# adaLN block: decayed linear attention, then top-2 mixture of experts

A Trainium2 kernel in raw Bass, and a series of changes to it. Each change is traced through the code, then its result is given.

The attention phase walks 32 groups of 512 tokens, and in each group eight head pairs, as a software pipeline: `unit(T, u, ahead)` gives the pair on which each stage works in step (T, u). PE projects `q` into `Q` and `k` into `K`, both PSUM banks that small dense jobs share, then forms scores, chunk updates `U` and outputs `NUM`. VectorE's `chain` turns the `U` of eight 64-token chunks into states in `s_mid` and carries the last one to the next group through the two-slot `carry`; ScalarE copies and exponentiates, GpSimd scales queries and normalises, and SP issues the printed loads and stores. The expert phase adds weighted expert outputs group by group while it routes the next group and normalises the one after. Counting semaphores, compared with unit or group numbers, order accesses across and within the engines.

## The inputs

The reference program's inputs, by name, type and shape:

~~~text
L0_attn_x: float32 [8, 2048, 256]
L0_attn_Wq: float32 [256, 1024]
L0_attn_Wk: float32 [256, 1024]
L0_attn_Wv: float32 [256, 1024]
L0_attn_Wo: float32 [1024, 256]
L0_attn_Wa: float32 [256, 16]
L0_attn_ba: float32 [16]
L0_ffn_gate_W: float32 [256, 8]
L0_ffn_gate_b: float32 [8]
L0_ffn_expert_W: float32 [8, 256, 256]
L0_ffn_expert_b: float32 [8, 256]
L0_c: float32 [8, 256]
L0_wmod: float32 [256, 1536]
~~~

## The kernel

This version passes the check below. Parts that the changes do not touch are left out, as marked.

~~~python
import concourse.bass as bass
from concourse import mybir
from contextlib import ExitStack
F32 = mybir.dt.float32
F32R = mybir.dt.float32r
ALU = mybir.AluOpType
ACT = mybir.ActivationFunctionType
AX_X = mybir.AxisListType.X
BATCH, SEQ, D = 8, 2048, 256
HEADS, DH = 16, 64
P_DIM = HEADS * DH
EXPERTS = 8
LN_EPS = 1e-5
DEN_EPS = 1e-6
DECAY_BIAS_SHIFT = 2.0
SCORE_EPS, W_THRES = 1e-4, 0.1
TOP_K = 2
GATE_FLOOR = 0.25
CH = 128
CK = 64
SLICE = CH // 4
NCH = 4
GT = CH * NCH
NCK = GT // CK
NG = BATCH * SEQ // GT
GPB = SEQ // GT
KT = D // 128
PAIRS = HEADS // 2
PT = P_DIM // 128
VW = DH + 1
LO = 32
ROWS_B = 64
def after(eng, sem, count):
    if isinstance(count, int) and count <= 0:
        return
    eng.wait_ge(sem, count)
def exists(T):
    return not isinstance(T, int) or 0 <= T < NG
def leads(T):
    return isinstance(T, int) and T == -1
def unit(T, u, ahead):
    Tn, p = (T, u + ahead) if u + ahead < PAIRS else (T + 1, u + ahead - PAIRS)
    return Tn, p, Tn * PAIRS + p
DENSE_JOBS = {(0, 0): ("h", 1, 0), (0, 1): ("wo", -1, 1), (1, 0): ("v", 0, 6), (1, 1): ("v", 0, 7), (2, 0): ("v", 1, 0),
# ... lines 45 to 75 left out
def adaln_block(nc, x, Wq, Wk, Wv, Wo, Wa, ba, gate_W, gate_b, expert_W, expert_b, c, wmod, out):
    tokens = x.rearrange("b (g c p) d -> (b g) p c d", p=CH, c=NCH)
    out_tokens = out.rearrange("b (g c p) d -> (b g) p c d", p=CH, c=NCH)
    x1_dram = nc.dram_tensor("x1_dram", [NG, CH, NCH, D], F32, kind="Internal").ap()
    rows_dram = nc.dram_tensor("rows_dram", [2, 2, PAIRS, 2, GT], F32, kind="Internal").ap()
    gates_dram = nc.dram_tensor("gates_dram", [2, BATCH, D], F32, kind="Internal").ap()
    with ExitStack() as keep:
        mod = keep.enter_context(nc.sbuf_tensor("mod", [128, 4, KT, BATCH], F32))
        ident = keep.enter_context(nc.sbuf_tensor("ident", [128, 128], F32))
        def psum(name, shape):
            return keep.enter_context(nc.psum_tensor(name, shape, F32))
# ... lines 87 to 90 left out
def attention_phase(nc, tokens, Wq, Wk, Wv, Wo, Wa, ba, c, wmod, x1_dram, gates_dram, rows_dram, mod, ident, bank):
    with ExitStack() as ctx:
        def sb(name, shape, dt=F32):
            return ctx.enter_context(nc.sbuf_tensor(name, shape, dt))
        def sem(name):
            return ctx.enter_context(nc.semaphore(name))
# ... lines 97 to 136 left out
        kd_sb = sb("kd_sb", [128, NCH, 128])
        s_mid = sb("s_mid", [128, 2, NCK - 1, VW])
        carry = sb("carry", [128, 2, PAIRS, VW])
        den = sb("den", [128, 2, NCH])
# ... lines 141 to 145 left out
        Q, K, SCORES, EXTRA, NUM = bank[0][:, :], bank[1][:, :], *bank[2:]
        U_ODD, U_EVEN = EXTRA[:, 0, :], EXTRA[:, 1, :]
        KTR, S = SCORES[:, :, 0:GT // 2], SCORES[:, :, GT // 2:GT]
        HT = [K, SCORES[:, 1, :]]
        MODS, GATES = [NUM[:, 1, :], SCORES[:, 0, :]], NUM[:, 0, :]
        KTR_S = SCORES[:, :, :].rearrange("p h (x t i) -> p h x t i", x=2, t=NCH)
        U = [(U_EVEN, U_ODD)[ch % 2][:, ch // 2 * VW:(ch // 2 + 1) * VW] for ch in range(NCK)]
        def o_bank(u):
            return SCORES[:, 0, :] if u else K
        wmod_loaded = [sem(f"wmod_loaded{i}") for i in range(2)]; small_loaded = sem("small_loaded"); w_loaded = [sem(f"w_loaded{i}") for i in range(5)]
        hi_split = sem("hi_split"); lo_split = sem("lo_split")
        consts_ready = sem("consts_ready"); ones_ready = sem("ones_ready"); fills = sem("fills")
        silu_e = sem("silu_e"); silu_step = sem("silu_step"); silu_ps = sem("silu_ps"); siluT_ready = sem("siluT_ready")
        mod_ps = sem("mod_ps"); mod_ready = sem("mod_ready"); gates_step = sem("gates_step")
        gates_stored = sem("gates_stored"); ga_loaded = sem("ga_loaded"); ba_ready = sem("ba_ready")
        x_loaded = sem("x_loaded"); res_loaded = sem("res_loaded"); x1_stored = sem("x1_stored")
        ln_step = sem("ln_step"); var_ready = sem("var_ready"); rstd_ready = sem("rstd_ready"); xn_ready = sem("xn_ready")
        hT_ps = sem("hT_ps"); h32_ready = sem("h32_ready"); h_hi_ready = sem("h_hi_ready"); h_lo_ready = sem("h_lo_ready")
        z_ps = sem("z_ps"); zb_ready = sem("zb_ready"); z_exp = sem("z_exp"); a_step = sem("a_step"); a_ready = sem("a_ready")
        arow_ps = sem("arow_ps"); a_row_ready = sem("a_row_ready"); lam_row_ready = sem("lam_row_ready")
        rows_stored = sem("rows_stored"); rows_seen = sem("rows_seen"); a_loaded = [sem(f"a_loaded{i}") for i in range(2)]; lam_loaded = [sem(f"lam_loaded{i}") for i in range(2)]
        v_ps = sem("v_ps"); v_ready = sem("v_ready")
        wo_ps = sem("wo_ps"); wo_scaled = sem("wo_scaled"); x1_ready = sem("x1_ready")
        stats_seen = sem("stats_seen"); norm_seen = sem("norm_seen"); inputs_seen = sem("inputs_seen")
        q_ps = sem("q_ps"); q_exp = sem("q_exp"); q_neg = sem("q_neg"); q_ready = sem("q_ready")
        k_ps = sem("k_ps"); k_exp = sem("k_exp"); k_neg = sem("k_neg"); k_ready = sem("k_ready")
        decay_ready = sem("decay_ready"); qs_ready = sem("qs_ready")
        s_ps = sem("s_ps"); p_ready = sem("p_ready")
        kd_ready = sem("kd_ready")
        u_ps = sem("u_ps"); eye_ready = sem("eye_ready"); state_step = sem("state_step")
        inter_ps = sem("inter_ps"); num_ps = sem("num_ps"); den_step = sem("den_step"); o_ready = sem("o_ready")
        oT_ps = sem("oT_ps"); oT32_ready = sem("oT32_ready"); oT_hi_ready = sem("oT_hi_ready"); oT_lo_ready = sem("oT_lo_ready")
        def wide(t, dims):
            return t.rearrange(f"p {dims} -> p ({dims})")
        v_flat = wide(v_sb[:, :, :, :], "c h v")
        p_flat = wide(p_sb[:, :, :, :, :], "a h t i")
        qk_flat, qs_flat, res_flat = qk_sb[:, CK:CK + 2 * GT], wide(qs_sb[:, :, :], "a n"), wide(x_res[:, :, :], "c d")
        wmod_part = [[p_flat[:, 0:3 * D], qk_flat[:, 0:3 * D]], [qs_flat[:, 0:3 * D], res_flat[:, 0:3 * D]]]
        W = KT * P_DIM
        WV, WK, WQ, WO0, WO1 = range(5)
        def kept(t, raw):
            return [(wide(t[:, i * (t.shape[1] // len(raw)):(i + 1) * (t.shape[1] // len(raw)), :], "k n"), r) for i, r in enumerate(raw)]
        ga_flat = wide(ga[:, :, :], "b d")
        big_w = [(w_hi["wv"], w_lo["wv"], [v_flat[:, 0:W]]), (w_hi["wk"], w_lo["wk"], [v_flat[:, W:2 * W]]),
                 (w_hi["wq"], w_lo["wq"], [ga_flat]),
                 (wo_hi[:, 0:PT // 2, :], wo_lo[:, 0:PT // 2, :], [res_flat]),
                 (wo_hi[:, PT // 2:, :], wo_lo[:, PT // 2:, :], [qs_flat])]
        LOADS = [8, 1, 1, 1, 1]
        SPLIT_AT = {0: (WQ,), 4: (WO0, WO1)}
        SMALL = 3
        MOD_A = 4
        ROW_STORES = 7
        SECTION = [0, 1, 3, 4]
        def place(hd, ch):
            m = (ch - hd) % NCK
            return m % 2, m // 2
        def v_col(p, hd):
            return p // 4 * 8 + hd * 4 + p % 4
        block = ctx.enter_context(nc.Block())
        @block.sync
        def _(sp):
            wm = wmod.rearrange("(k p) n -> p k n", p=128)
            sp.dma_start(c_sb, c).then_inc(small_loaded, 16)
            sp.dma_start(ba_raw[:, :], ba.partition_broadcast(128)).then_inc(small_loaded, 16)
            sp.dma_start(wa[:, :, :], Wa.rearrange("(k p) n -> p k n", p=128)).then_inc(small_loaded, 16)
            sp.dma_start(x_in[:, :, :], tokens[0]).then_inc(x_loaded, 16)
            def load_mods(half):
# ... lines 213 to 215 left out
            def load_weight(n, src):
                raws = big_w[n][2]
                rows = src.shape[0] // len(raws)
                for i, raw in enumerate(raws):
                    sp.dma_start(raw.rearrange("p (k n) -> p k n", n=src.shape[1]),
                                 src[i * rows:(i + 1) * rows].rearrange("(k p) n -> p k n", p=128)).then_inc(w_loaded[n], 16)
            wv_heads = Wv.rearrange("(k p) (b q h d) -> k b h p q d", p=128, b=2, q=PAIRS // 2, h=2)
            for kt in range(KT):
                for half in range(2):
                    for hd in range(2):
                        at = kt * P_DIM + (half * 2 + hd) * (P_DIM // 4)
                        sp.dma_start(big_w[WV][2][0][:, at:at + P_DIM // 4].rearrange("p (q d) -> p q d", d=DH),
                                     wv_heads[kt, half, hd]).then_inc(w_loaded[WV], 16)
            load_weight(WK, Wk)
            load_mods(1)
            load_weight(WQ, Wq)
            sp.wait_ge(mod_ps, 2)
            load_weight(WO0, Wo[0:P_DIM // 2])
            load_weight(WO1, Wo[P_DIM // 2:])
            sp.wait_ge(gates_step, 4)
            sp.dma_start(gates_dram.rearrange("s b d -> b s d"), gates).then_inc(gates_stored, 16)
            sp.wait_ge(gates_stored, 16)
            sp.wait_ge(lo_split, WQ + 1)
            sp.dma_start(ga[:, :, :], gates_dram[0].partition_broadcast(128)).then_inc(ga_loaded, 16)
            def store_rows(T, sT):
                dst = rows_dram[sT, 0].rearrange("q f (h t i) -> h f q t i", h=2, t=NCH)
                sp.wait_ge(a_row_ready, T + 1)
                src = [a_row[hd * PAIRS:(hd + 1) * PAIRS, :].rearrange("r (t f i) -> r t f i", f=2, i=CK) for hd in range(2)]
                sp.dma_start(dst[0, 0], src[0][:, :, 0, :]).then_inc(rows_stored, 16)
                sp.dma_start(dst[0, 1], src[0][:, :, 1, :]).then_inc(rows_stored, 16)
                sp.dma_start(dst[1, 0], src[1][:, :, 1, :]).then_inc(rows_stored, 16)
                sp.dma_start(dst[1, 1, :, 0:NCH - 1, :], src[1][:, 1:NCH, 0, :]).then_inc(rows_stored, 16)
                sp.dma_start(dst[1, 1, :, NCH - 1, :], src[1][:, 0, 0, :]).then_inc(rows_stored, 16)
                sp.wait_ge(lam_row_ready, T + 1)
                for hd in range(2):
                    sp.dma_start(rows_dram[sT, 1, :, hd, :], lam_row[hd * PAIRS:(hd + 1) * PAIRS, :]).then_inc(rows_stored, 16)
                sp.wait_ge(rows_stored, (T + 1) * 16 * ROW_STORES)
                sp.sem_inc(rows_seen)
            def step(T, place_in_batch, u):
                s = place_in_batch % 2
                Tb, pb, b = unit(T, u, 2)
                Tn, pn, n4 = unit(T, u, 4)
                sn = s if u + 4 < PAIRS else 1 - s
                if u == 1 and exists(T - 1):
                    after(sp, x1_ready, T * 2)
                    sp.dma_start(x1_dram[bass.ds(T - 1, 1)].rearrange("g p c d -> (g p) c d"), x_res[:, :, :])\
                      .then_inc(x1_stored, 16)
                if u == 1 and exists(T):
                    if isinstance(T, int) and T == 0:
                        sp.wait_ge(lo_split, WO0 + 1)
                    after(sp, x1_stored, T * 16)
                    sp.dma_start(x_res[:, :, :], tokens[bass.ds(T, 1)].rearrange("g p c d -> (g p) c d"))\
                      .then_inc(res_loaded, 16)
                if u == 1 and exists(T + 2):
                    sp.wait_ge(xn_ready, T + 2)
                    sp.dma_start(x_in[:, :, :], tokens[bass.ds(T + 2, 1)].rearrange("g p c d -> (g p) c d"))\
                      .then_inc(x_loaded, 16)
                if u == 4 and exists(T + 1):
                    store_rows(T + 1, 1 - s)
                if exists(Tn):
                    slot = pn % 2
                    if exists(Tb):
                        sp.wait_ge(decay_ready, b + 1)
                    for half in range(2):
                        sp.dma_start(a_bc[slot][half * CK:(half + 1) * CK, :], rows_dram[sn, 0, pn, half].partition_broadcast(CK))\
                          .then_inc(a_loaded[slot], 16)
                    if exists(Tb):
                        sp.wait_ge(state_step, (b + 1) * NCK)
                        sp.wait_ge(qs_ready, b + 1)
                    for hd in range(2):
                        sp.dma_start(lam_bc[slot][hd * DH:(hd + 1) * DH, :], rows_dram[sn, 1, pn, hd].partition_broadcast(DH))\
                          .then_inc(lam_loaded[slot], 16)
# ... lines 288 to 292 left out
        def _(pool):
# ... lines 294 to 307 left out
            pool.memset(eye8[:, :, :], 0.0).then_inc(fills, 1)
            pool.memset(first[:, :], 0.0).then_inc(fills, 1)
            pool.memset(later[:, :], 1.0).then_inc(fills, 1)
            pool.memset(half_neg[:, :], -0.5).then_inc(consts_ready, 1)
# ... lines 312 to 321 left out
            pool.wait_ge(consts_ready, 4)
            pool.tensor_copy(eye, eye8[:, 0, :]).then_inc(eye_ready, 1)
            reciprocal_deviation(0)
            ln_apply(0, range(NCH))
# ... lines 326 to 330 left out
            def add_residual(T, j):
# ... lines 332 to 334 left out
                rows = x_res[:, 2 * j:2 * j + 2, :]
                pool.tensor_tensor(rows, rows, xo[:, :, :], ALU.add).then_inc(x1_ready, 1)
            def step(T, place_in_batch, u):
                s = place_in_batch % 2
                n = T * PAIRS + u
                Ta, pa, a = unit(T, u, 3)
                na = pa % 2
                if u == 0 and exists(T - 1):
                    add_residual(T - 1, 0)
                if exists(T - 1) and (u == 1 or (u == 0 and not exists(T))):
                    add_residual(T - 1, 1)
                if exists(Ta):
                    if isinstance(Ta, int) and a == 0:
                        pool.wait_ge(lo_split, WO1 + 1)
                    pool.wait_ge(lam_loaded[na], (Ta * (PAIRS // 2) + pa // 2 + 1) * 32)
                    after(pool, inter_ps, a - 1)
                    pool.wait_ge(q_ready, a + 1)
                    pool.tensor_tensor(qs_sb[:, na, :], lam_bc[na][:, :], q_sb, ALU.mult).then_inc(qs_ready, 1)
                if u == 0 and exists(T + 1):
                    for kt in range(KT):
                        h_low(T + 1, 1 - s, kt)
                if exists(T):
                    pool.wait_ge(oT32_ready, n + 1)
                    pool.wait_ge(oT_hi_ready, n + 1)
                    pool.tensor_tensor(oT_lo[:, u, :], oT32[:, :], oT_hi[:, u, :].bitcast(F32), ALU.subtract).then_inc(oT_lo_ready, 1)
                if u == 6 and exists(T + 2):
                    reciprocal_deviation(T + 2)
                    ln_apply(T + 2, (0, 1))
                if u == 7 and exists(T + 2):
                    ln_apply(T + 2, (2, 3))
                if leads(T) and u == 4:
                    pool.wait_ge(lo_split, WK + 1)
                    pool.memset(v_sb[:, :, :, DH:VW], 1.0).then_inc(ones_ready, 1)
            attention_steps(pool, step)
        @block.scalar
        def _(act):
            act.wait_ge(small_loaded, 16 * SMALL)
            act.activation(c_e, c_sb, ACT.Exp, scale=-1.0).then_inc(silu_e, 1)
            def split_weight(n):
                hi, _, raws = big_w[n]
                act.wait_ge(w_loaded[n], 16 * LOADS[n])
                for part, raw in kept(hi, raws):
                    ins = act.activation(part, raw, ACT.Copy)
# ... lines 378 to 380 left out
            def v_out(T, half, t):
                act.wait_ge(v_ps, T * 8 + half * NCH + t + 1)
                hs = half * (HEADS // 2)
                act.activation(v_sb[:, t, hs:hs + HEADS // 2, 0:DH],
                               (Q if half == 1 and t == 3 else K)[:, :].rearrange("p (h d) -> p h d", d=DH), ACT.Copy).then_inc(v_ready, 1)
            def h_out(T, s):
                act.wait_ge(hT_ps, T * 2 + 2)
# ... lines 388 to 406 left out
            def exp_of_negative(a, x, t, x_ps, x_neg, x_exp):
# ... lines 408 to 410 left out
                act.activation(t, t, ACT.Exp, scale=-1.0).then_inc(x_exp, 1)
            def step(T, place_in_batch, u):
                s = place_in_batch % 2
                n = T * PAIRS + u
                Ta, _, a = unit(T, u, 3)
                if exists(Ta):
                    exp_of_negative(a, K, k_sb, k_ps, k_neg, k_exp)
                    after(act, qs_ready, a)
                    exp_of_negative(a, Q, q_sb, q_ps, q_neg, q_exp)
                def output_copies():
                    if exists(T):
                        after(act, oT_lo_ready, n)
                        act.wait_ge(oT_ps, n + 1)
                        act.activation(oT32[:, :], o_bank(u), ACT.Copy).then_inc(oT32_ready, 1)
                        act.activation(oT_hi[:, u, :], o_bank(u), ACT.Copy).then_inc(oT_hi_ready, 1)
                if u:
                    output_copies()
                dense_out(T, s, u, 0)
                dense_out(T, s, u, 1)
                if not u:
                    output_copies()
                if leads(T):
                    for k in SPLIT_AT.get(u, ()):
                        split_weight(k)
                if u == 2 and exists(T + 1):
                    act.wait_ge(zb_ready, T + 2)
                    act.activation(a_tok[:, :, :], a_tok[:, :, :], ACT.Exp, scale=-1.0).then_inc(z_exp, 1)
                if exists(Ta):
                    if isinstance(Ta, int) and a == 0:
                        act.wait_ge(gates_stored, 16)
                    act.wait_ge(decay_ready, a + 1)
                    act.wait_ge(s_ps, a + 1)
                    after(act, u_ps, a)
                    for t in range(NCH):
                        for hd in range(2):
                            ins = act.activation(kd_sb[:, t, hd * DH:(hd + 1) * DH],
                                                 KTR[:, hd, t * CK:(t + 1) * CK], ACT.Copy,
                                                 scale=decay[:, hd, t, CK - 1:CK])
                    ins.then_inc(kd_ready, 1)
            attention_steps(act, step)
        @block.tensor
        def _(pe):
# ... lines 453 to 474 left out
            modulation(0)
            def three_pass(dst, pairs):
                last = len(pairs) - 1
                for n, (s_hi, s_lo, m_hi, m_lo) in enumerate(pairs):
# ... lines 479 to 481 left out
                return mm
            def project(Tn, sn, p, w, dst, done):
                h, l = h_hi[sn], h_lo[sn]
                cols = slice(p * 128, (p + 1) * 128)
                three_pass(dst[:, :], [(w_hi[w][:, kt, cols], w_lo[w][:, kt, cols], h[:, kt, 0:GT], l[:, kt, 0:GT])
                                       for kt in range(KT)]).then_inc(done, 1)
            def k_bank_free(T, u):
# ... lines 489 to 494 left out
                if u >= 3 and exists(T + 1):
                    pe.wait_ge(v_ready, T * 8 + 8 + u - 2)
            def q_bank_free(T, u):
                if u == 0 and exists(T - 1):
                    pe.wait_ge(wo_scaled, T * 2 - 1)
                if u == 1 and exists(T - 1):
                    pe.wait_ge(wo_scaled, T * 2)
                if u == 2 and exists(T):
                    pe.wait_ge(v_ready, T * 8 + 8)
                if u == 3 and exists(T + 1):
                    pe.wait_ge(zb_ready, T + 2)
                if u == 4 and exists(T + 1):
                    pe.wait_ge(a_row_ready, T + 2)
                    pe.wait_ge(lam_row_ready, T + 2)
# ... lines 509 to 533 left out
            def v_job(T, s, half, t):
                n = T * 8 + half * NCH + t
                dst = Q if half == 1 and t == 3 else K
                if half == 1 and t == 2:
                    pe.wait_ge(oT_hi_ready, T * PAIRS + 1)
                    if exists(T + 1):
                        pe.wait_ge(h32_ready, T * 2 + 3)
                after(pe, v_ready, n - 1 if half == 1 and t == 3 else n)
                if isinstance(T, int) and T == 0 and n == 0:
                    pe.wait_ge(lo_split, WK + 1)
                pe.wait_ge(h_lo_ready, T * 2 + 2)
                for hd in range(2):
                    tok = slice(t * CH + hd * CK, (t + 1) * CH + hd * CK)
                    cols = slice((half * 2 + hd) * (P_DIM // 4), (half * 2 + hd + 1) * (P_DIM // 4))
                    mm = three_pass(dst[:, hd * D:(hd + 1) * D],
                                    [(h_hi[s][:, kt, tok], h_lo[s][:, kt, tok], w_hi["wv"][:, kt, cols],
                                      w_lo["wv"][:, kt, cols]) for kt in range(KT)])
                mm.then_inc(v_ps, 1)
            def wo_job(T, j):
                if j == 0:
                    pe.wait_ge(oT_lo_ready, T * PAIRS + PAIRS - 1)
                    if isinstance(T, int) and T == 0:
                        pe.wait_ge(lo_split, WO1 + 1)
                for pt in range(PT):
                    if j == 0 and pt == PT - 1:
                        pe.wait_ge(oT_lo_ready, T * PAIRS + PAIRS)
                    for i in range(2):
                        tok = slice((2 * j + i) * CH, (2 * j + i + 1) * CH)
                        dst = Q[:, i * D:(i + 1) * D]
                        pe.matmul(dst, oT_hi[:, pt, tok], wo_hi[:, pt, :], start=(pt == 0 and i == 0), stop=False)
                        pe.matmul(dst, oT_hi[:, pt, tok], wo_lo[:, pt, :], start=False, stop=False)
                        mm = pe.matmul(dst, oT_lo[:, pt, tok], wo_hi[:, pt, :], start=False, stop=(pt == PT - 1 and i == 1))
                mm.then_inc(wo_ps, 1)
            def dense_job(T, s, u, part):
                job, of, so, k = dense_at(T, s, u, part)
                if job == "wo":
                    wo_job(of, k)
                if job == "v":
                    v_job(of, so, k // NCH, k % NCH)
                if job == "h":
                    h_job(of)
                if job == "z":
                    z_job(of)
                if job == "a":
                    arow_job(of)
            def step(T, place_in_batch, u):
                s = place_in_batch % 2
                n = T * PAIRS + u
                Tc, pc, c = unit(T, u, 1)
                Tb, pb, b = unit(T, u, 2)
                Ta, pa, a = unit(T, u, 3)
                sa = s if u + 3 < PAIRS else 1 - s
                sc = s if u + 1 < PAIRS else 1 - s
                place_c = place_in_batch if u + 1 < PAIRS else (place_in_batch + 1) % GPB
                rows = [slice(i * CK, (i + 1) * CK) for i in range(2)]
                free = a if exists(Ta) or not isinstance(Ta, int) else max(0, min(a, NG * PAIRS))
                if exists(Ta):
                    pe.wait_ge(h_lo_ready, Ta * 2 + 2)
                    if isinstance(Ta, int) and a == 0:
                        pe.wait_ge(lo_split, WK + 1)
                    k_bank_free(T, u)
                    project(Ta, sa, pa, "wk", K, k_ps)
                    if isinstance(Ta, int) and a == 0:
                        pe.wait_ge(lo_split, WQ + 1)
                        q_bank_free(T, 3)
                        q_bank_free(T, 4)
                    after(pe, q_ready, a)
                    q_bank_free(T, u)
                    project(Ta, sa, pa, "wq", Q, q_ps)
                if exists(Tc):
                    pe.wait_ge(qs_ready, c + 1)
                    pe.wait_ge(state_step, c * NCK + NCK - 1)
                    after(pe, o_ready, c)
                    pe.sem_inc(inputs_seen)
                    first = 1 if place_c == 0 else 0
                    for ch in range(first, NCK):
                        state = carry[:, sc, pc, :] if ch == 0 else s_mid[:, pc % 2, ch - 1, :]
                        query = slice(ch * CK, (ch + 1) * CK)
                        for hd in range(2):
                            mm = pe.matmul(NUM[rows[ch % 2], hd, ch // 2 * VW:(ch // 2 + 1) * VW], qs_sb[rows[hd], pc % 2, query],
                                           state[rows[hd], :], start=(ch < first + 2), stop=False)
                    mm.then_inc(inter_ps, 1)
                if exists(Tb):
                    pe.wait_ge(kd_ready, b + 1)
                    if isinstance(Tb, int) and b == 0:
                        pe.wait_ge(ones_ready, 1)
                    pe.wait_ge(v_ready, Tb * 8 + (NCH if pb < PAIRS // 2 else 2 * NCH))
                    after(pe, state_step, b * NCK)
                    pe.sem_inc(inputs_seen)
                    for ch in range(NCK):
                        for hd in range(2):
                            half, t = place(hd, ch)
                            mm = pe.matmul(U[ch][rows[hd], :], kd_sb[rows[half], t, rows[hd]], v_sb[rows[half], t, v_col(pb, hd), :],
                                           start=True, stop=True)
                    mm.then_inc(u_ps, 1)
                if exists(Tc):
                    pe.wait_ge(inter_ps, c + 1)
                    pe.wait_ge(p_ready, c + 1)
                    pe.sem_inc(inputs_seen)
                    for ch in range(NCK):
                        for hd in range(2):
                            half, t = place(hd, ch)
                            mm = pe.matmul(NUM[rows[ch % 2], hd, ch // 2 * VW:(ch // 2 + 1) * VW], p_sb[rows[half], pc % 2, hd, t, :],
                                           v_sb[rows[half], t, v_col(pc, hd), :], start=False, stop=(ch >= NCK - 2))
                    mm.then_inc(num_ps, 1)
                def transpose_o():
                    if exists(T):
# ... lines 641 to 643 left out
                        elif exists(T + 1):
                            pe.wait_ge(h32_ready, T * 2 + 3)
                        else:
                            pe.wait_ge(v_ready, T * 8 + 6)
                        after(pe, oT_hi_ready, n)
# ... lines 649 to 657 left out
                if dense_at(T, s, u, 1)[0]:
                    if exists(Ta):
                        pe.wait_ge(q_ready, a + 1)
                    else:
                        q_bank_free(T, u)
                dense_job(T, s, u, 1)
                if not u:
                    transpose_o()
                if leads(T) and u == 0:
                    modulation(1)
                if exists(Ta):
# ... lines 669 to 679 left out
                    if isinstance(Ta, int) and a == 0:
                        pe.wait_ge(eye_ready, 1)
                    pe.sem_inc(inputs_seen)
                    for ch in range(NCK):
# ... lines 684 to 691 left out
        def _(dve):
# ... lines 693 to 711 left out
            def wo_out(T, s, j):
# ... lines 713 to 716 left out
                after(dve, x1_ready, T * 2 + j)
                gb = ga[:, bass.ds(b, 1), :].to_broadcast([128, 2, D])
                dve.tensor_tensor(xo[:, :, :], Q[:, :].rearrange("p (c d) -> p c d", d=D), gb,
                                  ALU.mult).then_inc(wo_scaled, 1)
            def ln_stats(T, ch):
                if ch == 0:
                    dve.wait_ge(x_loaded, T * 16 + 16)
                dve.bn_stats(stats[:, ch, :], x_in[:, ch, :]).then_inc(ln_step, 1)
            def ln_variance(T):
                after(dve, xn_ready, T)
                dve.wait_ge(ln_step, T * 8 + NCH)
                dve.sem_inc(stats_seen)
                for ch in range(NCH):
                    dve.bn_aggr(mean_var[:, ch, :], stats[:, ch, :]).then_inc(ln_step, 1)
                dve.wait_ge(ln_step, T * 8 + 8)
                dve.tensor_scalar(var_eps[:, :].unsqueeze(2), mean_var[:, :, 1:2], LN_EPS, None, ALU.add)\
                   .then_inc(var_ready, 1)
# ... lines 734 to 738 left out
            def sigmoid_step(T, k):
# ... lines 740 to 745 left out
                if k == 2:
                    after(dve, arow_ps, T)
                    dve.wait_ge(a_step, T * 2 + 2)
                    dve.tensor_scalar(a_cols[:, :, 0:HEADS], a_sig[:, :, :], later[:, 0:1], None, ALU.mult)
                    dve.tensor_scalar(a_cols[:, :, ROWS_B:ROWS_B + HEADS], a_sig[:, :, :], first[:, 0:1], None, ALU.mult)\
                       .then_inc(a_ready, 1)
            def decay_products(T):
                dve.wait_ge(arow_ps, T + 1)
                after(dve, rows_stored, T * 16 * ROW_STORES)
                dve.wait_ge(a_row_ready, T + 1)
                dve.tensor_tensor_scan(lam_row[:, :], a_row[:, :], Q[ROWS_B:ROWS_B + HEADS, :], 0.0,
                                       ALU.mult, ALU.add).then_inc(lam_row_ready, 1)
            def dense_out(T, s, u, part):
                job, of, so, k = dense_at(T, s, u, part)
                if job == "wo":
                    wo_out(of, so, k)
                if job == "z":
                    z_out(of)
                if job == "a":
                    decay_products(of)
            def chain(Tb, place_b, sb_, pb, b):
                entry, nb = carry[:, sb_, pb, :], pb % 2
                dve.wait_ge(lam_loaded[nb], (Tb * (PAIRS // 2) + pb // 2 + 1) * 32)
                dve.wait_ge(u_ps, b + 1)
                for ch in range(NCK):
                    src = entry if ch == 0 else s_mid[:, nb, ch - 1, :]
                    dst = s_mid[:, nb, ch, :] if ch < NCK - 1 else carry[:, 1 - sb_, pb, :]
                    if ch:
                        dve.wait_ge(state_step, b * NCK + ch)
                    if place_b == 0 and ch == 0:
                        dve.tensor_copy(dst, U[0]).then_inc(state_step, 1)
                        continue
                    dve.scalar_tensor_tensor(dst, src, lam_bc[nb][:, (ch + 1) * CK - 1:(ch + 1) * CK], U[ch],
                                             ALU.mult, ALU.add).then_inc(state_step, 1)
            def step(T, place_in_batch, u):
                s = place_in_batch % 2
                place_b = place_in_batch if u + 2 < PAIRS else (place_in_batch + 1) % GPB
                n = T * PAIRS + u
                Tc, pc, c = unit(T, u, 1)
                Tb, pb, b = unit(T, u, 2)
                Ta, pa, a = unit(T, u, 3)
                na = pa % 2
                sb_ = s if u + 2 < PAIRS else 1 - s
                if exists(Ta):
                    dve.wait_ge(k_exp, a + 1)
                    dve.scalar_tensor_tensor(k_sb, K[:, :], 1.0, k_sb, ALU.add, ALU.max).then_inc(k_ready, 1)
                    dve.wait_ge(q_exp, a + 1)
                    dve.scalar_tensor_tensor(q_sb, Q[:, :], 1.0, q_sb, ALU.add, ALU.max).then_inc(q_ready, 1)
                if exists(Ta):
                    after(dve, p_ready, a)
                    dve.wait_ge(a_loaded[na], (Ta * (PAIRS // 2) + pa // 2 + 1) * 32)
                    dve.tensor_tensor_scan(decay[:, :, :, :].rearrange("p h t i -> p (h t i)"), a_bc[na][:, :],
                                           eye8[:, :, :].rearrange("p c i -> p (c i)"), 0.0, ALU.mult, ALU.add).then_inc(decay_ready, 1)
                if exists(Tb):
                    chain(Tb, place_b, sb_, pb, b)
                if u != 7:
                    dense_out(T, s, u, 1)
                if leads(T):
                    for k in SPLIT_AT.get(u, ()):
                        split_weight(k)
                if exists(Tc):
                    dve.wait_ge(num_ps, c + 1)
                    num = NUM[:, :, 0:NCH * VW].rearrange("p h (c v) -> p h c v", v=VW)
                    after(dve, oT_ps, c)
                    dve.tensor_scalar(den[:, :, :].unsqueeze(3), num[:, :, :, DH:VW], DEN_EPS, None, ALU.add)\
                       .then_inc(den_step, 1)
                    dve.wait_ge(den_step, 2 * c + 1)
                    dve.reciprocal(rden[:, :, :], den[:, :, :]).then_inc(den_step, 1)
                    dve.wait_ge(den_step, 2 * c + 2)
                    dve.tensor_tensor(o_sb[:, :, :].rearrange("p c (h d) -> p h c d", d=DH), num[:, :, :, 0:DH],
                                      rden[:, :, :].unsqueeze(3).to_broadcast([128, 2, NCH, DH]), ALU.mult).then_inc(o_ready, 1)
                if u == 7:
                    dense_out(T, s, u, 1)
                if u == 2 and exists(T + 1):
                    sigmoid_step(T + 1, 0)
                if exists(Ta):
                    dve.wait_ge(decay_ready, a + 1)
                    dve.wait_ge(kd_ready, a + 1)
                    dve.tensor_tensor(p_sb[:, na, :, :, :].rearrange("p h t i -> p h (t i)"), S,
                                      decay[:, :, :, :].rearrange("p h t i -> p h (t i)"), ALU.mult).then_inc(p_ready, 1)
                if u == 2 and exists(T + 1):
                    sigmoid_step(T + 1, 1)
                    sigmoid_step(T + 1, 2)
                if 2 <= u < 2 + NCH and exists(T + 2):
                    ln_stats(T + 2, u - 2)
                    if u == 1 + NCH:
                        ln_variance(T + 2)
# ... lines 833 to 853 left out
def expert_phase(nc, x1_dram, gates_dram, gate_W, gate_b, expert_W, expert_b, out_tokens, mod, ident, bank):
    EW = EXPERTS * D
    EB = 512 // D
    BLOCKS = 2 * EXPERTS // EB
    EB_ROWS = 2 * LO + EXPERTS
    BLOCK_ADDS = 2 * EB
    with ExitStack() as ctx:
        def sb(name, shape, dt=F32):
            return ctx.enter_context(nc.sbuf_tensor(name, shape, dt))
        def sem(name):
            return ctx.enter_context(nc.semaphore(name))
# ... lines 865 to 891 left out
        Y = bank[0:2] + [bank[2][:, i, :] for i in range(2)]
        HT, GATE, BIAS = bank[3][:, 0, :], bank[3][:, 1, :], [bank[4][:, i, :] for i in range(2)]
# ... lines 894 to 905 left out
        ROUTE = 20
        ROUTE_BLOCK = 3
        ADDS = BLOCKS * BLOCK_ADDS
        def piece(t, q):
            return t[:, :, EB * q:EB * (q + 1), :].rearrange("p k e d -> p k (e d)")
# ... lines 911 to 942 left out
        def _(pool):
# ... lines 944 to 949 left out
            def result(T, s, pair):
# ... lines 951 to 958 left out
                pool.wait_ge(scaled, T * 2 + pair + 1)
                pool.tensor_tensor(rows, rows, a, ALU.add).then_inc(result_ready, 1)
            def group(T, s):
                if exists(T):
# ... lines 963 to 1088 left out
        def _(dve):
# ... lines 1090 to 1092 left out
            def split_low(q):
                dve.wait_ge(hi_split, q + 1)
                dve.tensor_tensor(piece(ew_lo, q), piece(ew_raw, q), piece(ew_hi, q).bitcast(F32), ALU.subtract)\
                   .then_inc(lo_split, 1)
            def add(T, s, m):
                j, k = m // BLOCK_ADDS, m % BLOCK_ADDS
                pair, q = j // (BLOCKS // 2), j % (BLOCKS // 2)
                i, e = k % 2, EB * q + k // 2
                if k < 2:
                    dve.wait_ge(y_ps, T * BLOCKS * 2 + 2 * j + i + 1)
                a = acc[s % 2][:, 2 * pair + i, :]
                if e == 0:
                    dve.wait_ge(acc_ready, T * 2 + pair + 1)
                else:
                    dve.wait_ge(y_added, T * ADDS + m - 1)
                y = Y[2 * (j % 2) + i]
                dve.scalar_tensor_tensor(a, y[:, (k // 2) * D:(k // 2 + 1) * D], comb[s % 2][:, 2 * pair + i, e:e + 1], a,
                                         ALU.mult, ALU.add).then_inc(y_added, 1)
            def ln_stats(Tn, xs, ch):
                if ch == 0:
                    dve.wait_ge(x1_loaded[xs], (Tn - xs) * (16 // GPB) + 16)
                dve.bn_stats(stats[:, ch, :], x1[xs][:, ch, :]).then_inc(ln_step, 1)
            def ln_variance(Tn):
                after(dve, xn_ready, Tn)
                dve.wait_ge(ln_step, Tn * 8 + NCH)
                dve.sem_inc(stats_seen)
                for ch in range(NCH):
                    dve.bn_aggr(mean_var[:, ch, :], stats[:, ch, :]).then_inc(ln_step, 1)
                dve.wait_ge(ln_step, Tn * 8 + 8)
                dve.tensor_scalar(var_eps[:, :].unsqueeze(2), mean_var[:, :, 1:2], LN_EPS, None, ALU.add)\
                   .then_inc(var_ready, 1)
# ... lines 1124 to 1135 left out
                def per_expert(t):
                    return t.unsqueeze(2).to_broadcast([128, NCH, EXPERTS])
# ... lines 1138 to 1176 left out
            def group(T, s):
                def adds(m0, m1):
                    if exists(T):
                        for m in range(m0, m1):
                            add(T, s, m)
                adds(0, 2 * BLOCK_ADDS)
                if exists(T + 1):
                    h_low(T + 1, (s + 1) % 2)
                adds(2 * BLOCK_ADDS, ROUTE_BLOCK * BLOCK_ADDS)
                first = ROUTE_BLOCK * BLOCK_ADDS
                def between(k):
                    if k <= 2 * NCH and k % 2:
                        if exists(T + 2):
                            ln_stats(T + 2, (s + 2) % GPB, k // 2)
                    elif leads(T):
                        if k <= 2 * (EXPERTS // EB):
                            split_low(k // 2 - 1)
                    elif exists(T):
                        add(T, s, first + (k // 2 - 1 if k <= 2 * NCH else k - NCH - 1))
                        if k == 2 * NCH + 2 and exists(T + 2):
                            ln_variance(T + 2)
                if exists(T + 1):
                    route(T + 1, (s + 1) % 2, between)
                    if leads(T):
                        ln_variance(T + 2)
                    adds(first + ROUTE - NCH, ADDS - BLOCK_ADDS)
                else:
                    adds(first, ADDS - BLOCK_ADDS)
                    if exists(T + 2):
                        for ch in range(NCH):
                            ln_stats(T + 2, (s + 2) % GPB, ch)
                    if exists(T + 2):
                        ln_variance(T + 2)
                adds(ADDS - BLOCK_ADDS, ADDS)
                if leads(T):
                    lo_rows = slice(2 * LO, EB_ROWS)
                    dve.wait_ge(eb_hi, 1)
                    dve.tensor_tensor(eb[lo_rows, :], eb_raw[lo_rows, :], eb[lo_rows, :].bitcast(F32), ALU.subtract)\
                       .then_inc(eb_ready, 1)
            expert_groups(dve, group)
_INS = ["L0_attn_x", "L0_attn_Wq", "L0_attn_Wk", "L0_attn_Wv", "L0_attn_Wo", "L0_attn_Wa", "L0_attn_ba",
        "L0_ffn_gate_W", "L0_ffn_gate_b", "L0_ffn_expert_W", "L0_ffn_expert_b", "L0_c", "L0_wmod"]
_OUTS = [((BATCH, SEQ, D), "float32")]
def kernel(**inputs):
    import numpy as _np
    import concourse.bacc as _bacc
    from concourse import mybir as _mybir
    from concourse.bass_utils import run_bass_kernel_spmd as _run
    nc = _bacc.Bacc("TRN2", target_bir_lowering=False, num_devices=1)
    arrays, args = {}, []
    for name in _INS:
        a = _np.ascontiguousarray(inputs[name])
        arrays[f"in_{name}_dram"] = a
        args.append(nc.dram_tensor(f"in_{name}_dram", a.shape, _mybir.dt.from_np(a.dtype), kind="ExternalInput").ap())
    for i, (shape, dtype) in enumerate(_OUTS):
        dt = _mybir.dt.from_np(_np.dtype(dtype))
        args.append(nc.dram_tensor(f"out_{i}_dram", shape, dt, kind="ExternalOutput").ap())
# ... lines 1234 to 1238 left out
~~~

## The check

Each version is built for the chip and then run in the instruction-level simulator with its race detector on. The run must end, and the outputs must be finite and agree with the reference within bounds. A version can fail by a data race (a PSUM bank conflict among them), a semaphore race, a deadlock, NaN or inf, wrong values, a read of memory that it has not written, or a refusal by the build. The simulator fills memory that was never written with NaN and refuses most reads of bytes that still belong to an earlier tile.

## Change 1, to the kernel above

~~~diff
--- before.py
+++ after.py
@@ -172,7 +172,7 @@
         decay_ready = sem("decay_ready"); qs_ready = sem("qs_ready")
         s_ps = sem("s_ps"); p_ready = sem("p_ready")
         kd_ready = sem("kd_ready")
-        u_ps = sem("u_ps"); eye_ready = sem("eye_ready"); state_step = sem("state_step")
+        u_ps = sem("u_ps"); eye_ready = sem("eye_ready"); entry_cleared = sem("entry_cleared"); state_step = sem("state_step")
         inter_ps = sem("inter_ps"); num_ps = sem("num_ps"); den_step = sem("den_step"); o_ready = sem("o_ready")
         oT_ps = sem("oT_ps"); oT32_ready = sem("oT32_ready"); oT_hi_ready = sem("oT_hi_ready"); oT_lo_ready = sem("oT_lo_ready")
         def wide(t, dims):
@@ -584,7 +584,6 @@
                 Ta, pa, a = unit(T, u, 3)
                 sa = s if u + 3 < PAIRS else 1 - s
                 sc = s if u + 1 < PAIRS else 1 - s
-                place_c = place_in_batch if u + 1 < PAIRS else (place_in_batch + 1) % GPB
                 rows = [slice(i * CK, (i + 1) * CK) for i in range(2)]
                 free = a if exists(Ta) or not isinstance(Ta, int) else max(0, min(a, NG * PAIRS))
                 if exists(Ta):
@@ -595,8 +594,6 @@
                     project(Ta, sa, pa, "wk", K, k_ps)
                     if isinstance(Ta, int) and a == 0:
                         pe.wait_ge(lo_split, WQ + 1)
-                        q_bank_free(T, 3)
-                        q_bank_free(T, 4)
                     after(pe, q_ready, a)
                     q_bank_free(T, u)
                     project(Ta, sa, pa, "wq", Q, q_ps)
@@ -605,13 +602,12 @@
                     pe.wait_ge(state_step, c * NCK + NCK - 1)
                     after(pe, o_ready, c)
                     pe.sem_inc(inputs_seen)
-                    first = 1 if place_c == 0 else 0
-                    for ch in range(first, NCK):
+                    for ch in range(NCK):
                         state = carry[:, sc, pc, :] if ch == 0 else s_mid[:, pc % 2, ch - 1, :]
                         query = slice(ch * CK, (ch + 1) * CK)
                         for hd in range(2):
                             mm = pe.matmul(NUM[rows[ch % 2], hd, ch // 2 * VW:(ch // 2 + 1) * VW], qs_sb[rows[hd], pc % 2, query],
-                                           state[rows[hd], :], start=(ch < first + 2), stop=False)
+                                           state[rows[hd], :], start=(ch < 2), stop=False)
                     mm.then_inc(inter_ps, 1)
                 if exists(Tb):
                     pe.wait_ge(kd_ready, b + 1)
@@ -765,6 +761,9 @@
                     decay_products(of)
             def chain(Tb, place_b, sb_, pb, b):
                 entry, nb = carry[:, sb_, pb, :], pb % 2
+                if place_b == 0:
+                    dve.memset(entry, 0.0).then_inc(entry_cleared, 1)
+                    dve.wait_ge(entry_cleared, Tb * (PAIRS // GPB) + pb + 1)
                 dve.wait_ge(lam_loaded[nb], (Tb * (PAIRS // 2) + pb // 2 + 1) * 32)
                 dve.wait_ge(u_ps, b + 1)
                 for ch in range(NCK):
@@ -772,9 +771,6 @@
                     dst = s_mid[:, nb, ch, :] if ch < NCK - 1 else carry[:, 1 - sb_, pb, :]
                     if ch:
                         dve.wait_ge(state_step, b * NCK + ch)
-                    if place_b == 0 and ch == 0:
-                        dve.tensor_copy(dst, U[0]).then_inc(state_step, 1)
-                        continue
                     dve.scalar_tensor_tensor(dst, src, lam_bc[nb][:, (ch + 1) * CK - 1:(ch + 1) * CK], U[ch],
                                              ALU.mult, ALU.add).then_inc(state_step, 1)
             def step(T, place_in_batch, u):
@@ -1193,20 +1189,16 @@
                             split_low(k // 2 - 1)
                     elif exists(T):
                         add(T, s, first + (k // 2 - 1 if k <= 2 * NCH else k - NCH - 1))
-                        if k == 2 * NCH + 2 and exists(T + 2):
-                            ln_variance(T + 2)
                 if exists(T + 1):
                     route(T + 1, (s + 1) % 2, between)
-                    if leads(T):
-                        ln_variance(T + 2)
                     adds(first + ROUTE - NCH, ADDS - BLOCK_ADDS)
                 else:
                     adds(first, ADDS - BLOCK_ADDS)
                     if exists(T + 2):
                         for ch in range(NCH):
                             ln_stats(T + 2, (s + 2) % GPB, ch)
-                    if exists(T + 2):
-                        ln_variance(T + 2)
+                if exists(T + 2):
+                    ln_variance(T + 2)
                 adds(ADDS - BLOCK_ADDS, ADDS)
                 if leads(T):
                     lo_rows = slice(2 * LO, EB_ROWS)
~~~

The change clears each batch's `carry` entry so that `chain` and the inter matmuls treat all chunks alike, drops two `q_bank_free` calls before the first `wq` projection, and calls the expert phase's `ln_variance` later. Two things are to be checked: whether every reader of `Q` finishes before that projection overwrites it, and whether the cleared `carry` entry is complete before the tensor engine reads it.

`Q` is `bank[0]`, and `project(Ta, sa, pa, "wq", Q, q_ps)` writes all its 128 partitions. Unit a = 0 comes at T = -1, u = 5. Between its `wk` and `wq` projections PE now waits only for `lo_split` at 3: `after(pe, q_ready, a)` has count 0, and `q_bank_free(-1, 5)` matches none of its printed branches, which cover u from 0 to 4.

`decay_products(0)` on VectorE scans `Q[ROWS_B:ROWS_B + HEADS, :]`, partitions 64-79, then raises `lam_row_ready`. The dropped `q_bank_free(T, 4)` waited for that count at 1. `lo_split` does not stand in for it: `split_weight(WQ)` is called at u == 0, while `sigmoid_step` fills `a_cols` for these rows only at u == 2. So PE may overwrite the rows before or during the scan. The PSUM page of the Trainium skill calls such a write and read on one bank and quadrant a collision.

The `carry` entry is in order: VectorE waits for `entry_cleared` before chunk 0, and PE waits for seven later `state_step` increments. The race on `Q` remains.

Verdict: it fails with a data race.

Result: the version failed with a data race.

~~~text
PsumBankConflict: PSUM bank conflict (core 0): DVE READ(bank0) and the earlier PE WRITE(bank0) both use PSUM bank 0, partitions 64-95, and nothing orders them: the earlier instruction is PE instruction #114 and engine DVE is only synchronized with PE instructions through #90. Two engines may not access one 2048-byte PSUM bank within the same 32-partition quadrant at the same time, reads included and whether or not their bytes overlap (here partitions 0-127 on PE and 64-79 on DVE): the bank is one single-ported RAM per partition and the hardware does not arbitrate. On trn2 the NEFF runs to completion and NRT reports TRAINIUM_NC_ERROR_TYPE_PSUM_COLLISION (NRT_EXEC_COMPLETED_WITH_ERR, code 1004), a colliding read can return corrupted data and a colliding Activation or DVE write is mostly dropped; measured for every pairing of a PE write, an Activation read or write and a DVE read or write in one block, clean across quadrants and across banks. Order the two with a semaphore wait, or put them on different banks. (neuron-cc's scheduler fences such pairs, in a pass concourse does not run; Tile serializes the accesses to each PSUM bank.)
[cut]
~~~

## Change 2, to the kernel above

~~~diff
--- before.py
+++ after.py
@@ -172,7 +172,7 @@
         decay_ready = sem("decay_ready"); qs_ready = sem("qs_ready")
         s_ps = sem("s_ps"); p_ready = sem("p_ready")
         kd_ready = sem("kd_ready")
-        u_ps = sem("u_ps"); eye_ready = sem("eye_ready"); state_step = sem("state_step")
+        u_ps = sem("u_ps"); eye_ready = sem("eye_ready"); entry_cleared = sem("entry_cleared"); state_step = sem("state_step")
         inter_ps = sem("inter_ps"); num_ps = sem("num_ps"); den_step = sem("den_step"); o_ready = sem("o_ready")
         oT_ps = sem("oT_ps"); oT32_ready = sem("oT32_ready"); oT_hi_ready = sem("oT_hi_ready"); oT_lo_ready = sem("oT_lo_ready")
         def wide(t, dims):
@@ -182,16 +182,15 @@
         qk_flat, qs_flat, res_flat = qk_sb[:, CK:CK + 2 * GT], wide(qs_sb[:, :, :], "a n"), wide(x_res[:, :, :], "c d")
         wmod_part = [[p_flat[:, 0:3 * D], qk_flat[:, 0:3 * D]], [qs_flat[:, 0:3 * D], res_flat[:, 0:3 * D]]]
         W = KT * P_DIM
-        WV, WK, WQ, WO0, WO1 = range(5)
+        WQ, WV, WK, WO0, WO1 = range(5)
         def kept(t, raw):
             return [(wide(t[:, i * (t.shape[1] // len(raw)):(i + 1) * (t.shape[1] // len(raw)), :], "k n"), r) for i, r in enumerate(raw)]
-        ga_flat = wide(ga[:, :, :], "b d")
-        big_w = [(w_hi["wv"], w_lo["wv"], [v_flat[:, 0:W]]), (w_hi["wk"], w_lo["wk"], [v_flat[:, W:2 * W]]),
-                 (w_hi["wq"], w_lo["wq"], [ga_flat]),
+        big_w = [(w_hi["wq"], w_lo["wq"], [v_flat[:, 0:W]]), (w_hi["wv"], w_lo["wv"], [v_flat[:, W:2 * W]]),
+                 (w_hi["wk"], w_lo["wk"], [p_flat, qk_flat]),
                  (wo_hi[:, 0:PT // 2, :], wo_lo[:, 0:PT // 2, :], [res_flat]),
                  (wo_hi[:, PT // 2:, :], wo_lo[:, PT // 2:, :], [qs_flat])]
-        LOADS = [8, 1, 1, 1, 1]
-        SPLIT_AT = {0: (WQ,), 4: (WO0, WO1)}
+        LOADS = [1, 8, 2, 1, 1]
+        SPLIT_AT = {0: (WQ,), 1: (WV,), 3: (WK,), 4: (WO0, WO1)}
         SMALL = 3
         MOD_A = 4
         ROW_STORES = 7
~~~

The change renumbers the weights as `WQ`, `WV`, `WK`, moves the staging of `wq`, `wv` and `wk`, extends `SPLIT_AT`, and declares `entry_cleared`. Two things are to be checked: whether each weight is split exactly once, in the order that the `lo_split` waits assume, and whether the `wk` loads into `p_flat` and `qk_flat` start only after `modulation` has read the `wmod_part` data there.

`SPLIT_AT` names the five numbers once each, at u = 0, 1, 3, 4 and 4, in rising order, so within that dict weight n is number n + 1 to be split. `LOADS` agrees with the DMAs: one for `WQ`, eight for `WV`, two for `WK`. The staging memory decides.

`wmod_part` begins with `p_flat[:, 0:3 * D]`, 768 columns. On SP, the one printed call of `load_mods` is `load_mods(1)`, after `load_weight(WK, Wk)`, so the `wmod` load of half 0 is taken to be queued ahead, in the lines left out. Then come eight `WV` DMAs and `load_weight(WK, Wk)`, whose first `raw` is now `p_flat`: 1024 columns over those 768. `load_weight` has no wait, and `sp.wait_ge(mod_ps, 2)` stands later, before `WO0`.

So the `Wk` DMA is issued without waiting for the `wmod` DMA to land or for `modulation(0)` to read it. The DMA page of the Trainium skill says that two DMAs on one queue are not ordered in their writes. Either may land last in `p_sb`, and the modulation can be computed from `Wk`.

Verdict: it fails with a data race.

Result: the version failed with a data race.

~~~text
RaceCondition: Single-core race (core 0)
WRITE(p_sb) without proper synchronization with prior op WRITE(p_sb) that updates wmod_loaded0 to 16, but this WRITE only waited on wmod_loaded0 >= 0. Both are SDMA packets (numbered per (queue, engine) ring, over the whole run, in the order their producers registered them): prior is packets on HWDGE queue of SP (qSPDynamicHW) engines 0,1,2,3,4,5,6,7,8,9,10,11,12,13,14,15 (#4 on engine 0); current is packets on HWDGE queue of SP (qSPDynamicHW) engines 0,1,2,3,4,5,6,7,8,9,10,11,12,13,14,15 (#14 on engine 0): same ring (engine 0), but no packet from #4 up to (not including) #14 carries DMB or WB [cut]
[cut]
~~~

## Change 3, to the kernel above

This one passes the check and is taken as given; later changes start from it.

~~~diff
--- before.py
+++ after.py
@@ -172,7 +172,7 @@
         decay_ready = sem("decay_ready"); qs_ready = sem("qs_ready")
         s_ps = sem("s_ps"); p_ready = sem("p_ready")
         kd_ready = sem("kd_ready")
-        u_ps = sem("u_ps"); eye_ready = sem("eye_ready"); state_step = sem("state_step")
+        u_ps = sem("u_ps"); eye_ready = sem("eye_ready"); entry_cleared = sem("entry_cleared"); state_step = sem("state_step")
         inter_ps = sem("inter_ps"); num_ps = sem("num_ps"); den_step = sem("den_step"); o_ready = sem("o_ready")
         oT_ps = sem("oT_ps"); oT32_ready = sem("oT32_ready"); oT_hi_ready = sem("oT_hi_ready"); oT_lo_ready = sem("oT_lo_ready")
         def wide(t, dims):
@@ -584,7 +584,6 @@
                 Ta, pa, a = unit(T, u, 3)
                 sa = s if u + 3 < PAIRS else 1 - s
                 sc = s if u + 1 < PAIRS else 1 - s
-                place_c = place_in_batch if u + 1 < PAIRS else (place_in_batch + 1) % GPB
                 rows = [slice(i * CK, (i + 1) * CK) for i in range(2)]
                 free = a if exists(Ta) or not isinstance(Ta, int) else max(0, min(a, NG * PAIRS))
                 if exists(Ta):
@@ -605,13 +604,12 @@
                     pe.wait_ge(state_step, c * NCK + NCK - 1)
                     after(pe, o_ready, c)
                     pe.sem_inc(inputs_seen)
-                    first = 1 if place_c == 0 else 0
-                    for ch in range(first, NCK):
+                    for ch in range(NCK):
                         state = carry[:, sc, pc, :] if ch == 0 else s_mid[:, pc % 2, ch - 1, :]
                         query = slice(ch * CK, (ch + 1) * CK)
                         for hd in range(2):
                             mm = pe.matmul(NUM[rows[ch % 2], hd, ch // 2 * VW:(ch // 2 + 1) * VW], qs_sb[rows[hd], pc % 2, query],
-                                           state[rows[hd], :], start=(ch < first + 2), stop=False)
+                                           state[rows[hd], :], start=(ch < 2), stop=False)
                     mm.then_inc(inter_ps, 1)
                 if exists(Tb):
                     pe.wait_ge(kd_ready, b + 1)
@@ -765,6 +763,9 @@
                     decay_products(of)
             def chain(Tb, place_b, sb_, pb, b):
                 entry, nb = carry[:, sb_, pb, :], pb % 2
+                if place_b == 0:
+                    dve.memset(entry, 0.0).then_inc(entry_cleared, 1)
+                    dve.wait_ge(entry_cleared, Tb * (PAIRS // GPB) + pb + 1)
                 dve.wait_ge(lam_loaded[nb], (Tb * (PAIRS // 2) + pb // 2 + 1) * 32)
                 dve.wait_ge(u_ps, b + 1)
                 for ch in range(NCK):
@@ -772,9 +773,6 @@
                     dst = s_mid[:, nb, ch, :] if ch < NCK - 1 else carry[:, 1 - sb_, pb, :]
                     if ch:
                         dve.wait_ge(state_step, b * NCK + ch)
-                    if place_b == 0 and ch == 0:
-                        dve.tensor_copy(dst, U[0]).then_inc(state_step, 1)
-                        continue
                     dve.scalar_tensor_tensor(dst, src, lam_bc[nb][:, (ch + 1) * CK - 1:(ch + 1) * CK], U[ch],
                                              ALU.mult, ALU.add).then_inc(state_step, 1)
             def step(T, place_in_batch, u):
@@ -1193,20 +1191,16 @@
                             split_low(k // 2 - 1)
                     elif exists(T):
                         add(T, s, first + (k // 2 - 1 if k <= 2 * NCH else k - NCH - 1))
-                        if k == 2 * NCH + 2 and exists(T + 2):
-                            ln_variance(T + 2)
                 if exists(T + 1):
                     route(T + 1, (s + 1) % 2, between)
-                    if leads(T):
-                        ln_variance(T + 2)
                     adds(first + ROUTE - NCH, ADDS - BLOCK_ADDS)
                 else:
                     adds(first, ADDS - BLOCK_ADDS)
                     if exists(T + 2):
                         for ch in range(NCH):
                             ln_stats(T + 2, (s + 2) % GPB, ch)
-                    if exists(T + 2):
-                        ln_variance(T + 2)
+                if exists(T + 2):
+                    ln_variance(T + 2)
                 adds(ADDS - BLOCK_ADDS, ADDS)
                 if leads(T):
                     lo_rows = slice(2 * LO, EB_ROWS)
~~~

## Change 4, on top of change 3

~~~diff
--- before.py
+++ after.py
@@ -773,6 +773,9 @@
                     dst = s_mid[:, nb, ch, :] if ch < NCK - 1 else carry[:, 1 - sb_, pb, :]
                     if ch:
                         dve.wait_ge(state_step, b * NCK + ch)
+                    if place_b == 0 and ch == 0:
+                        dve.tensor_copy(dst, U[0]).then_inc(state_step, 1)
+                        continue
                     dve.scalar_tensor_tensor(dst, src, lam_bc[nb][:, (ch + 1) * CK - 1:(ch + 1) * CK], U[ch],
                                              ALU.mult, ALU.add).then_inc(state_step, 1)
             def step(T, place_in_batch, u):
~~~

The change makes `chain` copy `U[0]` into `dst` for a batch's first chunk again, while the `memset` of `entry` and the full inter loop stay. Two things are to be checked: whether `state_step` still rises by `NCK` per unit on the copy path, and whether the zeros in `carry` are written before the inter matmul of chunk 0 reads them.

In `chain`, `ch` runs over 0 to 7. For `place_b == 0` and `ch == 0` the `tensor_copy` carries `.then_inc(state_step, 1)` and `continue` skips the other instruction; chunks 1 to 7 add one each. The unit adds 8, which is `NCK`, so the waits at `b * NCK + ch`, `c * NCK + NCK - 1` and `(b + 1) * NCK` keep their meaning. The copy reads `U[0]` behind `dve.wait_ge(u_ps, b + 1)` and writes the same `s_mid[:, nb, 0, :]`, with the value that zero times the decay plus `U[0]` would give.

The `memset` of `entry` comes first in `chain`, and VectorE then waits for `entry_cleared` at `Tb * 2 + pb + 1`. Batches begin at every fourth group and each adds 8 clears, so that count is reached only when this `memset` is complete. Only then is the copy issued. PE's inter matmul waits for `state_step` at `c * 8 + 7`, so at least seven increments of the unit follow the clear. Chunk 0 therefore reads finished zeros and contributes 0 to `NUM`.

Verdict: it passes the check.

Result: the version passed the check.
